# A change to a kernel

A Trainium2 kernel in raw Bass. Each change is traced through the code before it is run; then its result is given, and at the end why.

## The inputs

The reference program's inputs, by name, type and shape:

~~~text
x: float32 [128, 512]
src: int32 [4096]
dst: int32 [4096]
edge_attr_4: float32 [4096, 4]
edge_attr_8: float32 [4096, 8]
L0_gnn_ln1_w: float32 [512]
L0_gnn_ln1_b: float32 [512]
L0_gnn_w_in: float32 [1536, 512]
L0_gnn_b_in: float32 [1536]
L0_gnn_w_out: float32 [512, 512]
L0_gnn_b_out: float32 [512]
L0_gnn_ln2_w: float32 [512]
L0_gnn_ln2_b: float32 [512]
L0_gnn_w1: float32 [2048, 512]
L0_gnn_b1: float32 [2048]
L0_gnn_w2: float32 [512, 2048]
L0_gnn_b2: float32 [512]
L1_gnn_W_up0: float32 [128, 128]
L1_gnn_W_up1: float32 [128, 128]
L1_gnn_W_mlp1: float32 [8, 64]
L1_gnn_W_mlp2: float32 [64, 64]
L1_gnn_W_mlp3: float32 [64, 64]
L1_gnn_W_mlp4: float32 [64, 512]
L1_gnn_W_out0: float32 [256, 128]
L1_gnn_W_out1: float32 [256, 128]
L2_gnn_W1: float32 [512, 1024]
L2_gnn_b1: float32 [1024]
L2_gnn_W2: float32 [1024, 512]
L2_gnn_b2: float32 [512]
L2_gnn_eps: float32 [1]
L3_gnn_W1: float32 [512, 64]
L3_gnn_b1: float32 [64]
L3_gnn_W2: float32 [64, 512]
L3_gnn_b2: float32 [512]
~~~

## The kernel

This version passes the check below. Parts that the changes do not touch are left out, as marked.

~~~python
import concourse.bass as bass
from concourse import mybir
from contextlib import ExitStack
N = 128
D = 512
DB = D // 128
E = 4096
EC = E // 128
SB = 4
SBC = EC // SB
HALF = 512
H = 8
DH = D // H
F0 = 4 * D
F0B = F0 // 128
F2 = 2 * D
F2B = F2 // 128
F3 = 64
MUL = 128
RB = 8
HID = 64
EPS = 1e-5
NEG = -1e9
SILU_2MOM = 1.679177
AVG_NEIGH = 10.0
T_COUNTS, T_SOFT, T_ATTN, T_PROJ, T_NORM2, T_MLP, T_NORM3, T_LIFT = 4, 8, 9, 11, 19, 21, 26, 28
POOL_OH = 10
WARM = 11
UNROLL = 4
PATH_SCALE = SILU_2MOM * HID ** -0.5
LAG = 3
C_BQK, C_BV, C_LN1W, C_LN1B, C_LN2W, C_LN2B = 0, 8, 12, 16, 20, 24
C_B1, C_L2B1, C_EPS, C_Y = 28, 44, 52, 53
C_ALL = C_Y + 4 * EC
def gnn_stack(nc, x_d, cols_d, idx_d, srow_d, feat_d, wm1_d, wm23_d, w4_d, brow_d, b31_d,
              wqk_d, wv_d, wout_d, w1_d, w2_d, wup_d, wo_d, l2w1_d, l2w2_d, l3w1_d, l3w2_d, out_d):
    f32, bf16, f32r, i32 = mybir.dt.float32, mybir.dt.bfloat16, mybir.dt.float32r, mybir.dt.int32
    ALU, ACT, AX = mybir.AluOpType, mybir.ActivationFunctionType, mybir.AxisListType
    ctx = ExitStack()
    with ctx:
        base = (nc.sbuf_base + 63) // 64 * 64
        size = {f32: 4, f32r: 4, i32: 4, bf16: 2}
        def at(name, offset, shape, dt):
            return nc.alloc_sbuf_tensor_at(name, shape, dt, offset=offset)
        cursor = [base]
        def sb(name, shape, dt):
            n = size[dt]
            for s in shape[1:]:
                n *= s
            t = at(name, cursor[0], shape, dt)
            cursor[0] += (n + 63) // 64 * 64
            return t
        o_wqk = cursor[0]
        wqk = sb("wqk", [128, DB, 2 * D], f32)
        l2w1 = at("l2w1", o_wqk, [128, DB, F2], f32)
        o_wv = cursor[0]
        wv = sb("wv", [128, DB, D], f32)
        wout = sb("wout", [128, DB, D], f32)
        oh = at("oh", o_wv, [128, EC, 128], f32r)
        o_w1 = cursor[0]
        w1 = sb("w1", [128, 4, DB, 512], f32)
        o_w2 = cursor[0]
        w2 = sb("w2", [128, F0B, D], f32)
        wup = sb("wup", [128, 2, MUL], f32)
        wo = sb("wo", [128, 4, MUL], f32)
        wm1 = sb("wm1", [2 * RB, 128], f32)
        wm23 = sb("wm23", [128, 2, 128], f32)
        o_w4 = cursor[0]
        w4 = sb("w4", [128, 4 * MUL], f32)
        gsel = [at(f"gsel{i}", o_w4 + i * 512, [128, 128], f32r) for i in range(UNROLL)]
        w4hi = sb("w4hi", [128, 4 * MUL], f32r)
        w4lo = sb("w4lo", [128, 4 * MUL], f32r)
        l3w1 = sb("l3w1", [128, DB, F3], f32)
        l3w2 = sb("l3w2", [F3 + 1, D], f32)
        o_tpw = cursor[0]
        tpw = sb("tpw", [128, EC, 4 * MUL], f32)
        chunk_bytes = 4 * MUL * 4
        stk = [at(f"stk{s}", o_tpw + (26 + 2 * s) * chunk_bytes, [128, 2, HALF], f32r) for s in range(3)]
        stk.append(sb("stk3", [128, 2, HALF], f32r))
        qkT = at("qkT", o_tpw + 20 * chunk_bytes, [128, 8, 128], f32)
        prob = at("prob", o_tpw + 22 * chunk_bytes, [128, H, 128], f32)
        probT = at("probT", o_tpw + 24 * chunk_bytes, [128, H, 128], f32)
        l2w2 = at("l2w2", o_tpw, [128, F2B, D], f32)
        assert F2B == 8
        msg = at("msg", o_tpw + 8 * chunk_bytes, [128, 8, 128], f32)
        msgT = at("msgT", o_tpw + 10 * chunk_bytes, [128, 8, 128], f32)
        hid2T = at("hid2T", o_tpw + 12 * chunk_bytes, [128, F2B, 128], f32)
        hid0T = at("hid0T", o_wqk, [128, F0B, 128], f32)
        feat = at("feat", o_w1, [2 * RB, SB, HALF], f32)
        hid = [at(f"hid{i}", o_w1 + (i + 1) * 4 * SB * HALF, [128, SB, HALF], f32) for i in range(2)]
        ohs = at("ohs", o_w2, [128, EC, 128], bf16)
        ohd = at("ohd", o_w2 + EC * 256, [128, EC, 128], bf16)
        o = o_w1
        ysel = [at(f"ysel{i}", o + i * 1536, [128, 3, 128], f32) for i in range(UNROLL)]
        o += UNROLL * 1536
        tdot = [at(f"tdot{i}", o + i * 512, [128, 128], f32) for i in range(UNROLL)]
        o += UNROLL * 512
        src_i = at("src_i", o, [128, E], i32)
        assert o + 4 * E <= o_w2
        xup_hi = at("xup_hi", o_w2, [128, D], f32r)
        xup_lo = at("xup_lo", o_w2 + 2048, [128, D], f32r)
        o = o_w2 + 4096
        prod = [at(f"prod{i}", o + i * 3072, [128, 6, 128], f32) for i in range(UNROLL)]
        o += UNROLL * 3072
        ac_hi = [at(f"ac_hi{i}", o + i * 2048, [128, 512], f32r) for i in range(UNROLL)]
        o += UNROLL * 2048
        ac_lo = [at(f"ac_lo{i}", o + i * 2048, [128, 512], f32r) for i in range(UNROLL)]
        o += UNROLL * 2048
        assert o <= o_w2 + 4 * F0B * D
        warm = sb("warm", [128, D], bf16)
        cols = sb("cols", [128, C_ALL], f32)
        idx_i = sb("idx_i", [128, 2, EC], i32)
        end_f = sb("end_f", [128, 2, EC], f32)
        brow = sb("brow", [128, 3, D], f32)
        b31 = sb("b31", [128, F3], f32)
        ident = sb("ident", [128, 128], f32)
        iota_row = sb("iota_row", [128, 128], f32)
        iota_rb = sb("iota_rb", [128, 128], bf16)
        iota_p = sb("iota_p", [128, 1], f32)
        neghalf = sb("neghalf", [128, 1], f32)
        nscale = sb("nscale", [128, 1], f32)
# ... lines 122 to 128 left out
        hn = sb("hn", [128, D], f32)
        zn = sb("zn", [128, D], f32)
        xr = sb("xr", [128, D], f32)
        un = sb("un", [128, D], f32)
        hT = sb("hT", [128, DB, 128], f32)
        y0s = sb("y0s", [128, EC], f32)
        stats = sb("stats", [128, 6], f32)
        mv = sb("mv", [128, 2], f32)
        ve = sb("ve", [128, 1], f32)
        rstd = sb("rstd", [128, 1], f32)
        vn = sb("vn", [128, D], f32)
        smax = sb("smax", [128, H], f32)
        ssum = sb("ssum", [128, H], f32)
        srec = sb("srec", [128, H], f32)
        oT = sb("oT", [128, DB, 128], f32)
        r3 = sb("r3", [128, F3 + 1], f32)
        zT = sb("zT", [F3 + 1, 128], f32)
        assert cursor[0] <= nc.sbuf_usable_end, (cursor[0], nc.sbuf_usable_end)
        P = [ctx.enter_context(nc.psum_tensor(f"bank{i}", [128, 512], f32)) for i in range(8)]
        def sem(name):
            return ctx.enter_context(nc.semaphore(name))
        in_x, in_cols, in_idx, in_srow, in_feat, in_wm = (sem(f"in_{n}") for n in ("x", "cols", "idx", "srow", "feat", "wm"))
        in_w4, in_brow, in_wqk, in_wv, in_wout = (sem(f"in_{n}") for n in ("w4", "brow", "wqk", "wv", "wout"))
        in_small = sem("in_small")
        in_w1 = [sem(f"in_w1_{j}") for j in range(4)]
        in_w2 = [sem(f"in_w2_{j}") for j in range(4)]
        in_l2w1, in_l2w2, out_sent = sem("in_l2w1"), sem("in_l2w2"), sem("out_sent")
        consts_ready, iota_cast, zeroed, idx_cast = (
            sem(n) for n in ("consts_ready", "iota_cast", "zeroed", "idx_cast"))
        warm_ready = sem("warm_ready")
        var_ready, rstd_ready, dve_chain = sem("var_ready"), sem("rstd_ready"), sem("dve_chain")
        h_ready, hT_ready, hT_act, hT_dve = sem("h_ready"), sem("hT_ready"), sem("hT_act"), sem("hT_dve")
        rad_mm, rad_act, split_ready, w4_split = sem("rad_mm"), sem("rad_act"), sem("split_ready"), sem("w4_split")
        hi_ready, tpw_mm, tpw_act, tpw_dve = sem("hi_ready"), sem("tpw_mm"), sem("tpw_act"), sem("tpw_dve")
        onehots_pool = sem("onehots_pool")
        onehots, counts_mm, counts_ready = sem("onehots"), sem("counts_mm"), sem("counts_ready")
        qk_mm, v_mm, qk_ready, v_ready = sem("qk_mm"), sem("v_mm"), sem("qk_ready"), sem("v_ready")
        scores_mm, max_ready, exp_ready, prob_ready = sem("scores_mm"), sem("max_ready"), sem("exp_ready"), sem("prob_ready")
        probT_mm, probT_act, probT_dve = sem("probT_mm"), sem("probT_act"), sem("probT_dve")
        o_mm, o_ready, proj_mm, hb_ready, xr_ready = (
            sem("o_mm"), sem("o_ready"), sem("proj_mm"), sem("hb_ready"), sem("xr_ready"))
        up_mm, up_act, up_dve, down_mm, res_ready = sem("up_mm"), sem("up_act"), sem("up_dve"), sem("down_mm"), sem("res_ready")
        lift_mm, lift_hi, lift_ready = sem("lift_mm"), sem("lift_hi"), sem("lift_ready")
        gsel_ready, oh_ready, ysel_ready = sem("gsel_ready"), sem("oh_ready"), sem("ysel_ready")
        y0s_ready, y0_in = sem("y0s_ready"), sem("y0_in")
        t0_ready, ac_ready, ac_rounded, ac_left = sem("t0_ready"), sem("ac_ready"), sem("ac_rounded"), sem("ac_left")
        gathered, t_steps, prod_ready, scattered = sem("gathered"), sem("t_steps"), sem("prod_ready"), sem("scattered")
        msg_dve, msg_act, msgT_mm, msgT_dve, msgT_act = (
            sem("msg_dve"), sem("msg_act"), sem("msgT_mm"), sem("msgT_dve"), sem("msgT_act"))
        l1_mm, l1_done = sem("l1_mm"), sem("l1_done")
        rst_mm, rst_ready, up2_mm, up2_act, up2_dve, down2_mm, hb2_ready = (
            sem(n) for n in ("rst_mm", "rst_ready", "up2_mm", "up2_act", "up2_dve", "down2_mm", "hb2_ready"))
        r3_mm, r3_ready, z3_mm, z3_ready, out_mm, out_ready = (
            sem(n) for n in ("r3_mm", "r3_ready", "z3_mm", "z3_ready", "out_mm", "out_ready"))
        by_dve = (1, 2, 26, 27)
        def taken(c):
            n = sum(1 for k in by_dve if k <= c)
            return (tpw_dve, n) if c in by_dve else (tpw_act, c + 1 - n)
        def path_views(c):
            return (tpw[:, c, :].rearrange("p (q u) -> p q u", q=4), P[4 + c % 4][:, :].rearrange("p (q u) -> p q u", q=4))
        def y_of(c, m):
            return cols[:, bass.ds(C_Y + 4 * c + m, 1)]
        block = ctx.enter_context(nc.Block())
        @block.sync
        def _(sp):
            sp.dma_start(xs[:, :], x_d).then_inc(in_x, 16)
            sp.dma_start(idx_i[:, :, :], idx_d).then_inc(in_idx, 16)
            sp.dma_start(cols[:, :], cols_d).then_inc(in_cols, 16)
            sp.dma_start(w4[:, :], w4_d).then_inc(in_w4, 16)
            sp.dma_start(wqk[:, :, :], wqk_d).then_inc(in_wqk, 16)
            sp.dma_start(wv[:, :, :], wv_d).then_inc(in_wv, 16)
            sp.dma_start(brow[:, :, :], brow_d.partition_broadcast(128)).then_inc(in_brow, 16)
            sp.dma_start(wout[:, :, :], wout_d).then_inc(in_wout, 16)
            sp.dma_start(wup[:, :, :], wup_d).then_inc(in_small, 16)
            sp.dma_start(wo[:, :, :], wo_d).then_inc(in_small, 16)
            sp.dma_start(l3w1[:, :, :], l3w1_d).then_inc(in_small, 16)
            sp.dma_start(l3w2[:, :], l3w2_d).then_inc(in_small, 16)
            sp.dma_start(b31[:, :], b31_d.partition_broadcast(128)).then_inc(in_small, 16)
            sp.wait_ge(rad_mm, 12)
            sp.wait_ge(split_ready, 2 * SB)
            for j in range(4):
                sp.dma_start(w1[:, j, :, :], w1_d[:, j, :, :]).then_inc(in_w1[j], 16)
            sp.wait_ge(counts_mm, 2)
            for j in range(4):
                sp.dma_start(w2[:, 4 * j:4 * j + 4, :], w2_d[:, 4 * j:4 * j + 4, :]).then_inc(in_w2[j], 16)
            sp.wait_ge(up_mm, F0B)
            sp.dma_start(src_i[:, :], srow_d.partition_broadcast(128)).then_inc(in_srow, 16)
            sp.wait_ge(down_mm, 1)
            sp.dma_start(l2w1[:, :, :], l2w1_d).then_inc(in_l2w1, 16)
            sp.wait_ge(prod_ready, F2B)
            sp.dma_start(l2w2[:, :, :], l2w2_d).then_inc(in_l2w2, 16)
            for g in range(2):
                half = slice(g * 256, g * 256 + 256)
                sp.wait_ge(out_ready, g + 1)
                sp.dma_start(out_d[:, half], un[:, half]).then_inc(out_sent, 16)
            sp.wait_ge(out_sent, 32)
        @block.gpsimd
        def _(pool):
            pool.memset(neghalf[:, :], -0.5).then_inc(consts_ready, 1)
            pool.iota(iota_row[:, :], pattern=[[1, 128]], base=0, channel_multiplier=0,
                      allow_small_or_imprecise_dtypes=True).then_inc(consts_ready, 1)
            pool.iota(iota_p[:, :], pattern=[[1, 1]], base=0, channel_multiplier=1,
                      allow_small_or_imprecise_dtypes=True).then_inc(consts_ready, 1)
            pool.memset(ident[:, :], 0.0).then_inc(zeroed, 1)
            pool.wait_ge(zeroed, 1)
            pool.affine_select(out=ident[:, :], in_=ident[:, :], compare_op=ALU.not_equal, fill=1.0,
                               base=0, pattern=[[-1, 128]], channel_multiplier=1).then_inc(consts_ready, 1)
            def root(n):
                pool.wait_ge(var_ready, n)
                pool.tensor_tensor(rstd[:, :], ve[:, :], neghalf[:, :], ALU.pow).then_inc(rstd_ready, 1)
            pool.wait_ge(consts_ready, 4)
            root(1)
            root(2)
            pool.wait_ge(idx_cast, 1)
            for c in range(EC - POOL_OH, EC):
                pool.tensor_scalar(ohd[:, c, :], iota_row[:, :], end_f[:, 1, c:c + 1], None,
                                   ALU.is_equal).then_inc(onehots_pool, 1)
            pool.wait_ge(h_ready, 1)
            pool.wait_ge(in_brow, 16)
            pool.tensor_tensor(un[:, :], hn[:, :], brow[:, 0, :], ALU.add).then_inc(hb_ready, 1)
            pool.tensor_tensor(xs[:, :], xs[:, :], brow[:, 1, :], ALU.add).then_inc(hb_ready, 1)
            root(3)
            pool.wait_ge(xr_ready, 1)
            pool.wait_ge(hb_ready, 2)
            pool.tensor_tensor(xs[:, :], xs[:, :], xr[:, :], ALU.add).then_inc(hb_ready, 1)
            pool.wait_ge(proj_mm, 1)
            for c in range(EC):
                pool.tensor_scalar(oh[:, c, :], iota_row[:, :], end_f[:, 1, c:c + 1], None,
                                   ALU.is_equal).then_inc(oh_ready, 1)
            root(4)
            pool.wait_ge(in_srow, 16)
            pool.wait_ge(w4_split, 1)
            def select(c):
                if c >= UNROLL:
                    pool.wait_ge(gathered, c - UNROLL + 1)
                pool.tensor_scalar(gsel[c % UNROLL][:, :], src_i[:, c * 128:(c + 1) * 128], iota_p[:, :], None,
                                   ALU.is_equal).then_inc(gsel_ready, 1)
            for c in range(UNROLL):
                select(c)
            for c in range(EC):
                b = c % UNROLL
                pool.wait_ge(ac_rounded, c + 1)
                pool.tensor_tensor(ac_lo[b][:, :], prod[b][:, 1:5, :].rearrange("p q u -> p (q u)"), ac_hi[b][:, :],
                                   ALU.subtract).then_inc(ac_left, 1)
                if c + UNROLL < EC:
                    select(c + UNROLL)
            root(5)
            pool.wait_ge(h_ready, 5)
            pool.tensor_tensor(xs[:, :], xs[:, :], brow[:, 2, :], ALU.add).then_inc(hb2_ready, 1)
            pool.wait_ge(rstd_ready, 5)
            pool.tensor_scalar(un[:, :], hn[:, :], rstd[:, :], None, ALU.mult).then_inc(hb2_ready, 1)
            pool.wait_ge(hb2_ready, 2)
            pool.tensor_tensor(xs[:, :], xs[:, :], un[:, :], ALU.add).then_inc(hb2_ready, 1)
            root(6)
        @block.scalar
        def _(act):
            act.dma_start(feat[:, :, :], feat_d).then_inc(in_feat, 16)
            act.dma_start(wm1[:, :], wm1_d).then_inc(in_wm, 16)
            act.dma_start(wm23[:, :, :], wm23_d).then_inc(in_wm, 16)
            act.preload_act_table(ACT.Silu)
            def radial(layer):
                for s in range(SB):
                    act.wait_ge(rad_mm, SB * layer + s + 1)
                    scale = RB ** -0.5 if layer == 0 else SILU_2MOM * HID ** -0.5
                    act.activation(hid[layer % 2][:, s, :], P[4 + s][:, :], ACT.Silu,
                                   scale=scale).then_inc(rad_act, 1)
            def tpw_out(cs):
                for c in cs:
                    if c not in by_dve:
                        act.wait_ge(tpw_mm, c + 1)
                        act.activation(tpw[:, c, :], P[4 + c % 4][:, :], ACT.Copy,
                                       scale=PATH_SCALE).then_inc(tpw_act, 1)
            def xn_out(w, b):
                for j in (2, 3):
                    act.activation(hT[:, j, :], P[1][:, (j - 2) * 128:(j - 1) * 128], ACT.Identity,
                                   scale=cols[:, w + j:w + j + 1],
                                   bias=cols[:, b + j:b + j + 1]).then_inc(hT_act, 1)
            radial(0)
            act.wait_ge(in_cols, 16)
            act.wait_ge(hT_ready, 1)
            xn_out(C_LN1W, C_LN1B)
# ... lines 310 to 319 left out
            for g in range(2):
                act.wait_ge(max_ready, g + 1)
                for b in range(4):
                    s = 4 * g + b
                    act.activation(prob[:, s, :], prob[:, s, :], ACT.Exp, bias=smax[:, s:s + 1],
                                   accum_out=ssum[:, s:s + 1]).then_inc(exp_ready, 1)
            tpw_out(range(1, T_SOFT))
            act.wait_ge(probT_mm, 2)
            act.activation(probT[:, 4:8, :], P[1][:, :], ACT.Copy).then_inc(probT_act, 1)
            tpw_out(range(T_SOFT, T_NORM2))
            act.wait_ge(hT_ready, 2)
            xn_out(C_LN2W, C_LN2B)
            tpw_out(range(T_NORM2, T_MLP))
            for j in range(1, F0B, 2):
                act.wait_ge(up_mm, j + 1)
                act.activation(hid0T[:, j, :], P[j % 3][:, 0:128], ACT.Relu,
                               bias=cols[:, C_B1 + j:C_B1 + j + 1]).then_inc(up_act, 1)
            tpw_out(range(T_MLP, T_NORM3))
            act.wait_ge(hT_ready, 3)
            act.activation(hT[:, 2:4, :], P[1][:, 0:256], ACT.Copy).then_inc(hT_act, 1)
            tpw_out(range(T_NORM3, EC))
            def weigh(c, k, first):
                act.wait_ge(gathered, c + 1)
                act.activation(tdot[k][:, :], P[k][:, 128:256], ACT.Copy, scale=y_of(c, 1)).then_inc(t0_ready, 1)
                if not first:
                    act.wait_ge(scattered, c - UNROLL + 1)
                one = oh[:, bass.ds(c, 1), :].rearrange("p a n -> p (a n)").bitcast(f32)
                for m in range(3):
                    last = act.activation(ysel[k][:, m, :], one, ACT.Copy, scale=y_of(c, m + 1))
                last.then_inc(ysel_ready, 1)
            def rounded(c, k):
                act.wait_ge(ac_ready, c + 1)
                act.activation(ac_hi[k][:, :], prod[k][:, 1:5, :].rearrange("p q u -> p (q u)"),
                               ACT.Copy).then_inc(ac_rounded, 1)
            act.wait_ge(oh_ready, EC)
            for k in range(UNROLL):
                weigh(k, k, True)
                if k >= 1:
                    rounded(k - 1, k - 1)
            with act.Fori(1, EC // UNROLL) as i:
                for k in range(UNROLL):
                    weigh(i * UNROLL + k, k, False)
                    rounded(i * UNROLL + (k - 1), (k - 1) % UNROLL)
            rounded(EC - 1, UNROLL - 1)
            act.wait_ge(scattered, EC)
            act.activation(msg[:, 4:7, :], P[7][:, 0:384], ACT.Copy).then_inc(msg_act, 1)
            act.activation(msg[:, 7, :], P[7][:, 384:512], ACT.Copy, scale=3.0 ** -0.5).then_inc(msg_act, 1)
            act.wait_ge(msgT_mm, 2)
            act.activation(msgT[:, 4:8, :], P[1][:, :], ACT.Copy).then_inc(msgT_act, 1)
            for j in range(1, F2B, 2):
                act.wait_ge(up2_mm, j + 1)
                act.activation(hid2T[:, j, :], P[(1, 2, 4, 5)[j % 4]][:, 0:128], ACT.Relu,
                               bias=cols[:, C_L2B1 + j:C_L2B1 + j + 1]).then_inc(up2_act, 1)
            act.wait_ge(hT_ready, 4)
            act.activation(hT[:, 2:4, :], P[1][:, 0:256], ACT.Copy).then_inc(hT_act, 1)
        @block.vector
        def _(dve):
            chained = [0]
            def link(ins):
                chained[0] += 1
                ins.then_inc(dve_chain, 1)
                dve.wait_ge(dve_chain, chained[0])
            def stat(src):
                link(dve.bn_stats(stats[:, :], src))
                link(dve.bn_aggr(mv[:, :], stats[:, :]))
                dve.tensor_scalar(ve[:, :], mv[:, 1:2], EPS, None, ALU.add).then_inc(var_ready, 1)
            def relu_norm(n):
                stat(xs[:, :])
                link(dve.tensor_scalar(hn[:, :], xs[:, :], mv[:, 0:1], 0.0, ALU.subtract, ALU.max))
                dve.wait_ge(rstd_ready, n)
                ins = dve.tensor_scalar(hn[:, :], hn[:, :], rstd[:, :], None, ALU.mult)
                ins.then_inc(h_ready, 1)
            def relu_center():
                stat(xs[:, :])
                dve.tensor_scalar(hn[:, :], xs[:, :], mv[:, 0:1], 0.0, ALU.subtract, ALU.max).then_inc(h_ready, 1)
            def affine_norm(src, n):
                stat(src)
                dve.wait_ge(rstd_ready, n)
                dve.tensor_scalar(zn[:, :], src, mv[:, 0:1], rstd[:, :], ALU.subtract, ALU.mult)\
                   .then_inc(h_ready, 1)
            def tpw_out(cs):
                for c in cs:
                    if c not in by_dve:
                        continue
                    dve.wait_ge(tpw_mm, c + 1)
                    if c < T_MLP:
                        dve.tensor_scalar(tpw[:, c, :], P[4 + c % 4][:, :], PATH_SCALE, None,
                                          ALU.mult).then_inc(tpw_dve, 1)
                    else:
                        w, q = path_views(c)
                        dve.tensor_scalar(w[:, 1:3, :], q[:, 1:3, :], y0s[:, c:c + 1], None, ALU.mult)
                        dve.tensor_scalar(w[:, 0:4:3, :], q[:, 0:4:3, :], PATH_SCALE, None, ALU.mult).then_inc(tpw_dve, 1)
            def times_y0(c):
                dve.wait_ge(*taken(c))
                dve.tensor_scalar(tpw[:, c, 128:384], tpw[:, c, 128:384], cols[:, C_Y + 4 * c:C_Y + 4 * c + 1], None,
                                  ALU.mult).then_inc(y0_in, 1)
            dve.memset(warm[:, :], 0.0).then_inc(warm_ready, 1)
            dve.wait_ge(in_x, 16)
            relu_norm(1)
            dve.wait_ge(h_ready, 1)
            affine_norm(hn[:, :], 2)
            dve.wait_ge(consts_ready, 4)
            link(dve.tensor_copy(iota_rb[:, :], iota_row[:, :]))
            dve.wait_ge(in_idx, 16)
            dve.tensor_copy(end_f[:, :, :], idx_i[:, :, :]).then_inc(idx_cast, 1)
            dve.wait_ge(idx_cast, 1)
            def onehot(k, t, cs):
                for c in cs:
                    dve.tensor_scalar(t[:, c, :], iota_rb[:, :], end_f[:, k, c:c + 1], None,
                                      ALU.is_equal).then_inc(onehots, 1)
            onehot(0, ohs, range(12))
            dve.wait_ge(in_cols, 16)
            dve.wait_ge(hT_ready, 1)
            for j in (0, 1):
                dve.tensor_scalar(hT[:, j, :], P[0][:, j * 128:(j + 1) * 128],
                                  cols[:, C_LN1W + j:C_LN1W + j + 1], cols[:, C_LN1B + j:C_LN1B + j + 1],
                                  ALU.mult, ALU.add).then_inc(hT_dve, 1)
            dve.tensor_scalar(y0s[:, :], cols[:, C_Y:C_Y + 4 * EC:4], PATH_SCALE, None, ALU.mult).then_inc(y0s_ready, 1)
            dve.wait_ge(in_w4, 16)
            link(dve.tensor_copy(w4hi[:, :], w4[:, :]))
            dve.tensor_tensor(w4lo[:, :], w4[:, :], w4hi[:, :], ALU.subtract).then_inc(w4_split, 1)
            onehot(0, ohs, range(12, EC))
            onehot(1, ohd, range(EC - POOL_OH))
# ... lines 443 to 450 left out
            for g in range(2):
                dve.wait_ge(qk_mm, g + 1)
                dve.tensor_tensor(qkT[:, 4 * g:4 * g + 4, :],
                                  P[2 + g][:, :].rearrange("p (b n) -> p b n", b=4),
                                  cols[:, C_BQK + 4 * g:C_BQK + 4 * g + 4].unsqueeze(2).broadcast_to([128, 4, 128]),
                                  ALU.add).then_inc(qk_ready, 1)
            dve.wait_ge(counts_mm, 1)
            link(dve.tensor_tensor(adj[:, :], P[1][:, 0:128], ident[:, :], ALU.add))
            dve.tensor_scalar(eps1[:, :], cols[:, C_EPS:C_EPS + 1], 1.0, None, ALU.add).then_inc(dve_chain, 1)
            link(dve.tensor_scalar(mask[:, :], adj[:, :], 0.5, NEG, ALU.is_lt, ALU.mult))
            chained[0] += 1
# ... lines 462 to 464 left out
            for g in range(2):
# ... lines 466 to 471 left out
                link(dve.tensor_reduce(smax[:, 4 * g:4 * g + 4], prob[:, 4 * g:4 * g + 4, :], AX.X, ALU.max))
                dve.tensor_scalar(smax[:, 4 * g:4 * g + 4], smax[:, 4 * g:4 * g + 4], -1.0, None,
                                  ALU.mult).then_inc(max_ready, 1)
            tpw_out(range(0, T_SOFT))
            dve.wait_ge(counts_mm, 2)
            dve.tensor_tensor(cnt_ds[:, :], P[0][:, 0:128], ident[:, :], ALU.add).then_inc(counts_ready, 1)
            for g in range(2):
                dve.wait_ge(exp_ready, 4 * g + 4)
                link(dve.reciprocal(srec[:, 4 * g:4 * g + 4], ssum[:, 4 * g:4 * g + 4]))
                for b in range(4):
                    s = 4 * g + b
                    dve.tensor_scalar(prob[:, s, :], prob[:, s, :], srec[:, s:s + 1], None,
                                      ALU.mult).then_inc(prob_ready, 1)
            dve.wait_ge(probT_mm, 1)
# ... lines 486 to 521 left out
            dve.scalar_tensor_tensor(out=xup_lo[:, :], in0=P[2][:, :], scalar=nscale[:, :], in1=xup_hi[:, :],
                                     op0=ALU.mult, op1=ALU.subtract).then_inc(lift_ready, 1)
            def messages(c, k, first):
                g, p, t = P[k], prod[k], tdot[k]
                w = tpw[:, bass.ds(c, 1), :].rearrange("p a (q u) -> p (a q) u", q=4)
# ... lines 527 to 566 left out
            dve.wait_ge(rstd_ready, 5)
            dve.tensor_scalar(cnt_n[:, :], cnt_sd[:, :], rstd[:, :], None, ALU.mult).then_inc(h_ready, 1)
            dve.wait_ge(rst_mm, 1)
            dve.tensor_copy(hT[:, :, :], P[0][:, :].rearrange("p (b n) -> p b n", b=4)).then_inc(rst_ready, 1)
# ... lines 571 to 584 left out
            link(dve.scalar_tensor_tensor(out=r3[:, 0:F3], in0=P[2][:, 0:F3], scalar=rstd[:, :], in1=b31[:, :],
                                          op0=ALU.mult, op1=ALU.add))
            dve.tensor_scalar(r3[:, 0:F3], r3[:, 0:F3], 0.0, None, ALU.max).then_inc(r3_ready, 1)
            dve.wait_ge(z3_mm, 1)
            dve.tensor_copy(zT[:, :], P[4][0:F3 + 1, 0:128]).then_inc(z3_ready, 1)
# ... lines 590 to 594 left out
        def _(pe):
            def transposes(src, n, dsts, signal):
                for j in range(n):
                    last = pe.transpose(dsts[j], src[j], ident[:, :])
                last.then_inc(signal, 1)
            def radial(layer):
                for s in range(SB):
                    if layer == 0:
                        pe.matmul(P[4 + s][:, :], wm1[:, :], feat[:, s, :], start=True, stop=True).then_inc(rad_mm, 1)
                    else:
                        pe.wait_ge(rad_act, SB * (layer - 1) + s + 1)
                        pe.matmul(P[4 + s][:, :], wm23[:, layer - 1, :], hid[(layer - 1) % 2][:, s, :],
                                  start=True, stop=True).then_inc(rad_mm, 1)
            def paths(cs):
                for c in cs:
                    s, half, col = c // SBC, c % SBC // 4, c % 4 * 128
                    if c >= 4:
                        pe.wait_ge(*taken(c - 4))
                    h = stk[s][:, half, col:col + 128]
                    pe.matmul(P[4 + c % 4][:, :], h, w4hi[:, :], start=True, stop=False)
                    pe.matmul(P[4 + c % 4][:, :], h, w4lo[:, :], start=False, stop=True).then_inc(tpw_mm, 1)
            def counts(bank, a, b):
                for c in range(EC):
                    last = pe.matmul(bank[:, 0:128], a[:, c, :], b[:, c, :], start=c == 0, stop=c == EC - 1)
                last.then_inc(counts_mm, 1)
            def blocks(src):
                return [src[:, j * 128:(j + 1) * 128] for j in range(4)]
            two_banks = [P[j // 2][:, (j % 2) * 128:(j % 2 + 1) * 128] for j in range(4)]
            pe.wait_ge(warm_ready, 1)
            for _ in range(WARM):
                pe.matmul(P[0][:, :], warm[:, 0:128], warm[:, :], start=True, stop=True)
            pe.wait_ge(in_feat, 16)
            pe.wait_ge(in_wm, 32)
            radial(0)
            pe.wait_ge(consts_ready, 4)
# ... lines 630 to 636 left out
            for b in range(8):
                for j in range(DB):
                    last = pe.matmul(P[2 + b // 4][:, b % 4 * 128:(b % 4 + 1) * 128], wqk[:, j, b * 128:(b + 1) * 128],
                                     hT[:, j, :], start=j == 0, stop=j == DB - 1)
                if b % 4 == 3:
                    last.then_inc(qk_mm, 1)
            pe.wait_ge(in_wv, 16)
            for j in range(DB):
                last = pe.matmul(P[0][:, :], hT[:, j, :], wv[:, j, :], start=j == 0, stop=j == DB - 1)
            last.then_inc(v_mm, 1)
            pe.wait_ge(onehots, 2 * EC - POOL_OH)
# ... lines 648 to 650 left out
            for g in range(2):
                rows = slice(64 * g, 64 * g + 64)
                for b in range(4):
                    last = pe.matmul(P[2 + g][:, b * 128:(b + 1) * 128], qkT[rows, b, :], qkT[rows, 4 + b, :],
                                     start=True, stop=True)
                last.then_inc(scores_mm, 1)
            pe.wait_ge(w4_split, 1)
            pe.wait_ge(split_ready, 2 * SB)
            paths(range(0, T_COUNTS))
# ... lines 660 to 669 left out
            for g in range(2):
# ... lines 671 to 674 left out
                for b in range(4):
                    h = 2 * b + g
                    last = pe.matmul(P[2][64 * g:64 * g + 64, b * 128:(b + 1) * 128], vn[:, h * DH:(h + 1) * DH],
                                     probT[:, 4 * g + b, :], start=True, stop=True)
            last.then_inc(o_mm, 1)
            paths(range(T_ATTN, T_PROJ))
            pe.wait_ge(o_ready, 1)
            pe.wait_ge(in_wout, 16)
            for j in range(DB):
                last = pe.matmul(P[3][:, :], oT[:, j, :], wout[:, j, :], start=j == 0, stop=j == DB - 1)
            last.then_inc(proj_mm, 1)
            paths(range(T_PROJ, T_NORM2))
# ... lines 687 to 691 left out
            def down(j):
                if j % 4 == 0:
                    pe.wait_ge(in_w2[j // 4], 16)
                if j % 2:
                    pe.wait_ge(up_act, j // 2 + 1)
                else:
                    pe.wait_ge(up_dve, j // 2 + 1)
                return pe.matmul(P[3][:, :], hid0T[:, j, :], w2[:, j, :], start=j == 0, stop=j == F0B - 1)
            for f in range(F0B):
                if f % 4 == 0:
                    pe.wait_ge(in_w1[f // 4], 16)
                for j in range(DB):
                    last = pe.matmul(P[f % 3][:, 0:128], w1[:, f // 4, j, f % 4 * 128:(f % 4 + 1) * 128],
                                     hT[:, j, :], start=j == 0, stop=j == DB - 1, skip_group_check=True)
                last.then_inc(up_mm, 1)
                if f >= 2:
                    down(f - 2)
            down(F0B - 2)
            down(F0B - 1).then_inc(down_mm, 1)
            paths(range(T_MLP, T_NORM3))
            pe.wait_ge(in_small, 80)
            pe.wait_ge(h_ready, 4)
            views = [hn[:, 0:128]] + [hn[:, 128 + m:512:3] for m in range(3)]
            transposes(views, 4, two_banks, hT_ready)
            paths(range(T_NORM3, T_LIFT))
            pe.wait_ge(hT_act, 5)
            pe.wait_ge(hT_dve, 5)
            for j in range(4):
                last = pe.matmul(P[2][:, j * 128:(j + 1) * 128], hT[:, j, :], wup[:, min(j, 1), :], start=True, stop=True)
            last.then_inc(lift_mm, 1)
            paths(range(T_LIFT, EC))
            pe.wait_ge(lift_ready, 1)
            def gather(c, k, first):
                pe.wait_ge(gsel_ready, c + 1)
                if not first:
                    pe.wait_ge(prod_ready, c - UNROLL + 1)
                pe.matmul(P[k][:, :], gsel[k][:, :], xup_hi[:, :], start=True, stop=False)
                pe.matmul(P[k][:, :], gsel[k][:, :], xup_lo[:, :], start=False, stop=True).then_inc(gathered, 1)
            def scatter(c, k):
                p, first, last = prod[k], c == 0, c == EC - 1
                pe.wait_ge(ysel_ready, c + 1)
                pe.wait_ge(prod_ready, c + 1)
                for m in range(3):
                    pe.matmul(P[7][:, m * 128:(m + 1) * 128], ysel[k][:, m, :], p[:, 0, :],
                              start=first and m == 0, stop=last, skip_group_check=True)
                pe.matmul(P[7][:, 384:512], oh[:, c, :].bitcast(f32), p[:, 5, :], start=False, stop=last,
                          skip_group_check=True)
                pe.wait_ge(ac_rounded, c + 1)
                pe.matmul(P[6][:, :], oh[:, c, :], ac_hi[k][:, :], start=first, stop=False,
                          skip_group_check=True)
                pe.wait_ge(ac_left, c + 1)
                pe.matmul(P[6][:, :], oh[:, c, :], ac_lo[k][:, :], start=False, stop=last,
                          skip_group_check=True).then_inc(scattered, 1)
            pe.wait_ge(oh_ready, EC)
            for c in range(EC + LAG):
                if c == LAG:
                    pe.wait_ge(*taken(EC - 2))
                    pe.wait_ge(*taken(EC - 1))
                if c < EC:
# ... lines 751 to 763 left out
            for n, (j, ja) in enumerate(((0, 7), (4, 1), (5, 2), (6, 3))):
                g = 0 if n == 0 else 2
                pe.matmul(P[4][:, n * 128:(n + 1) * 128], msgT[:, j, :], wo[:, g, :], start=True, stop=False)
                last = pe.matmul(P[4][:, n * 128:(n + 1) * 128], msgT[:, ja, :], wo[:, g + 1, :], start=False, stop=True)
            last.then_inc(l1_mm, 1)
            pe.wait_ge(h_ready, 6)
            for j in range(DB):
                last = pe.matmul(P[0][:, j * 128:(j + 1) * 128], hn[:, j * 128:(j + 1) * 128], cnt_n[:, :],
                                 start=True, stop=True)
            last.then_inc(rst_mm, 1)
            pe.wait_ge(rst_ready, 1)
# ... lines 775 to 777 left out
            def down2(j):
                if j % 2:
                    pe.wait_ge(up2_act, j // 2 + 1)
                else:
                    pe.wait_ge(up2_dve, j // 2 + 1)
                return pe.matmul(P[3][:, :], hid2T[:, j, :], l2w2[:, j, :], start=j == 0, stop=j == F2B - 1)
            for f in range(F2B):
                for j in range(DB):
                    last = pe.matmul(P[(1, 2, 4, 5)[f % 4]][:, 0:128], l2w1[:, j, f * 128:(f + 1) * 128], hT[:, j, :],
                                     start=j == 0, stop=j == DB - 1, skip_group_check=True)
                last.then_inc(up2_mm, 1)
                if f >= 2:
# ... lines 790 to 795 left out
            pe.wait_ge(hT_act, 6)
            for j in range(DB):
                last = pe.matmul(P[2][:, 0:F3], hT[:, j, :], l3w1[:, j, :], start=j == 0, stop=j == DB - 1)
            last.then_inc(r3_mm, 1)
            pe.wait_ge(r3_ready, 2)
            pe.matmul(P[4][0:F3 + 1, 0:128], r3[:, :], cnt_ds[:, :], start=True, stop=True).then_inc(z3_mm, 1)
            pe.wait_ge(z3_ready, 1)
            for g in range(2):
                pe.matmul(P[5 + g][:, 0:256], zT[:, :], l3w2[:, g * 256:g * 256 + 256],
                          start=True, stop=True).then_inc(out_mm, 1)
def kernel(**inputs):
    import numpy as np
# ... lines 808 to 811 left out
    def per_partition(v):
        return v.reshape(-1, 128).T
    def k_major(w):
        return w.reshape(-1, 128, w.shape[1]).transpose(1, 0, 2)
    def twice(w):
        r, c = w.shape
        t = np.zeros((2 * r, 2 * c), w.dtype)
        t[:r, :c] = w
        t[r:, c:] = w
        return t
# ... lines 822 to 824 left out
    y = a['edge_attr_4'].reshape(EC, 128, 4).transpose(1, 0, 2).reshape(128, 4 * EC)
    w2b = np.concatenate([a['L3_gnn_W2'], a['L3_gnn_b2'][None]], 0)
    arrays = {
        'x': a['x'],
        'cols': np.concatenate([per_partition(b_in[:2 * D]), per_partition(b_in[2 * D:]),
                                per_partition(a['L0_gnn_ln1_w']), per_partition(a['L0_gnn_ln1_b']),
                                per_partition(a['L0_gnn_ln2_w']), per_partition(a['L0_gnn_ln2_b']),
                                per_partition(a['L0_gnn_b1']), per_partition(a['L2_gnn_b1']),
                                np.broadcast_to(a['L2_gnn_eps'], (128, 1)), y], 1),
        'idx': np.stack([src.reshape(EC, 128).T, dst.reshape(EC, 128).T], 1),
        'srow': src,
        'feat': a['edge_attr_8'].reshape(SB, 2, HALF, RB).transpose(1, 3, 0, 2).reshape(2 * RB, SB, HALF),
        'wm1': twice(a['L1_gnn_W_mlp1']),
        'wm23': np.stack([twice(a['L1_gnn_W_mlp2']), twice(a['L1_gnn_W_mlp3'])], 1),
# ... lines 839 to 843 left out
        'wout': k_major(a['L0_gnn_w_out'].T),
        'w1': k_major(a['L0_gnn_w1'].T).reshape(128, DB, 4, 512).transpose(0, 2, 1, 3),
        'w2': k_major(a['L0_gnn_w2'].T),
        'wup': np.stack([a['L1_gnn_W_up0'], a['L1_gnn_W_up1']], 1),
# ... lines 848 to 855 left out
    args = [nc.dram_tensor(k, v.shape, _mybir.dt.from_np(v.dtype), kind="ExternalInput").ap() for k, v in arrays.items()]
    out = nc.dram_tensor("out", (N, D), _mybir.dt.float32, kind="ExternalOutput").ap()
# ... lines 858 to 861 left out
~~~

## The check

Each version is built for the chip and then run in the instruction-level simulator with its race detector on. The run must end, and the outputs must be finite and agree with the reference within bounds. A version can fail by a data race, a semaphore race, a deadlock, NaN or inf, wrong values, a read of memory that it has not written, or a refusal by the build. The simulator fills memory that was never written with NaN and refuses most reads of bytes that still belong to an earlier tile. The race detector takes semaphore waits and drains, with what follows from them, as order. Queue order serves between TensorE's matmuls and transposes, except in the row-tile case below; on another engine it does not order a compute instruction's write after an earlier compute instruction's read, whatever the distance. It also counts as data races, when nothing orders them, two engines on one PSUM bank and 32-partition quadrant, reads included; two matmuls from different row tiles of one tiling mode into one bank and quadrant; and two Pool instructions in which different Q7 cores both read or both write the same 16 partitions, the cores being counted from each operand's start partition. A wait on an engine's compute instruction covers its earlier compute instructions. Most reads of SBUF or PSUM bytes last written under another tensor's name are refused, padding included.

## Change 1, to the kernel above

~~~diff
--- before.py
+++ after.py
@@ -65,9 +65,7 @@
         wo = sb("wo", [128, 4, MUL], f32)
         wm1 = sb("wm1", [2 * RB, 128], f32)
         wm23 = sb("wm23", [128, 2, 128], f32)
-        o_w4 = cursor[0]
         w4 = sb("w4", [128, 4 * MUL], f32)
-        gsel = [at(f"gsel{i}", o_w4 + i * 512, [128, 128], f32r) for i in range(UNROLL)]
         w4hi = sb("w4hi", [128, 4 * MUL], f32r)
         w4lo = sb("w4lo", [128, 4 * MUL], f32r)
         l3w1 = sb("l3w1", [128, DB, F3], f32)
@@ -86,17 +84,20 @@
         msgT = at("msgT", o_tpw + 10 * chunk_bytes, [128, 8, 128], f32)
         hid2T = at("hid2T", o_tpw + 12 * chunk_bytes, [128, F2B, 128], f32)
         hid0T = at("hid0T", o_wqk, [128, F0B, 128], f32)
+        assert 4 * 128 * (F0B + EC // 2) <= 4 * DB * 2 * D
+        o_src = (o_wqk + 4 * 128 * F0B, o_w1)
+        src_i = [at(f"src_i{g}", o_src[g], [128, E // 2], i32) for g in range(2)]
+        gsel = [at(f"gsel{g}", o_src[g], [128, EC // 2, 128], f32r) for g in range(2)]
         feat = at("feat", o_w1, [2 * RB, SB, HALF], f32)
         hid = [at(f"hid{i}", o_w1 + (i + 1) * 4 * SB * HALF, [128, SB, HALF], f32) for i in range(2)]
         ohs = at("ohs", o_w2, [128, EC, 128], bf16)
         ohd = at("ohd", o_w2 + EC * 256, [128, EC, 128], bf16)
-        o = o_w1
+        o = o_w1 + 4 * 128 * (EC // 2)
         ysel = [at(f"ysel{i}", o + i * 1536, [128, 3, 128], f32) for i in range(UNROLL)]
         o += UNROLL * 1536
         tdot = [at(f"tdot{i}", o + i * 512, [128, 128], f32) for i in range(UNROLL)]
         o += UNROLL * 512
-        src_i = at("src_i", o, [128, E], i32)
-        assert o + 4 * E <= o_w2
+        assert o <= o_w2
         xup_hi = at("xup_hi", o_w2, [128, D], f32r)
         xup_lo = at("xup_lo", o_w2 + 2048, [128, D], f32r)
         o = o_w2 + 4096
@@ -147,7 +148,8 @@
         P = [ctx.enter_context(nc.psum_tensor(f"bank{i}", [128, 512], f32)) for i in range(8)]
         def sem(name):
             return ctx.enter_context(nc.semaphore(name))
-        in_x, in_cols, in_idx, in_srow, in_feat, in_wm = (sem(f"in_{n}") for n in ("x", "cols", "idx", "srow", "feat", "wm"))
+        in_x, in_cols, in_idx, in_feat, in_wm = (sem(f"in_{n}") for n in ("x", "cols", "idx", "feat", "wm"))
+        in_srow = [sem(f"in_srow_{g}") for g in range(2)]
         in_w4, in_brow, in_wqk, in_wv, in_wout = (sem(f"in_{n}") for n in ("w4", "brow", "wqk", "wv", "wout"))
         in_small = sem("in_small")
         in_w1 = [sem(f"in_w1_{j}") for j in range(4)]
@@ -211,9 +213,12 @@
             sp.wait_ge(counts_mm, 2)
             for j in range(4):
                 sp.dma_start(w2[:, 4 * j:4 * j + 4, :], w2_d[:, 4 * j:4 * j + 4, :]).then_inc(in_w2[j], 16)
+            sp.wait_ge(qk_mm, 2)
+            sp.dma_start(src_i[0][:, :], srow_d[0:E // 2].partition_broadcast(128)).then_inc(in_srow[0], 16)
             sp.wait_ge(up_mm, F0B)
-            sp.dma_start(src_i[:, :], srow_d.partition_broadcast(128)).then_inc(in_srow, 16)
+            sp.dma_start(src_i[1][:, :], srow_d[E // 2:E].partition_broadcast(128)).then_inc(in_srow[1], 16)
             sp.wait_ge(down_mm, 1)
+            sp.wait_ge(gathered, EC // 2)
             sp.dma_start(l2w1[:, :, :], l2w1_d).then_inc(in_l2w1, 16)
             sp.wait_ge(prod_ready, F2B)
             sp.dma_start(l2w2[:, :, :], l2w2_d).then_inc(in_l2w2, 16)
@@ -255,23 +260,21 @@
             for c in range(EC):
                 pool.tensor_scalar(oh[:, c, :], iota_row[:, :], end_f[:, 1, c:c + 1], None,
                                    ALU.is_equal).then_inc(oh_ready, 1)
+            def select(c):
+                g, i = divmod(c, EC // 2)
+                pool.tensor_scalar(gsel[g][:, i, :], src_i[g][:, i * 128:(i + 1) * 128], iota_p[:, :], None, ALU.is_equal).then_inc(gsel_ready, 1)
+            pool.wait_ge(in_srow[0], 16)
+            for c in range(EC // 2):
+                select(c)
             root(4)
-            pool.wait_ge(in_srow, 16)
-            pool.wait_ge(w4_split, 1)
-            def select(c):
-                if c >= UNROLL:
-                    pool.wait_ge(gathered, c - UNROLL + 1)
-                pool.tensor_scalar(gsel[c % UNROLL][:, :], src_i[:, c * 128:(c + 1) * 128], iota_p[:, :], None,
-                                   ALU.is_equal).then_inc(gsel_ready, 1)
-            for c in range(UNROLL):
-                select(c)
+            pool.wait_ge(in_srow[1], 16)
             for c in range(EC):
                 b = c % UNROLL
                 pool.wait_ge(ac_rounded, c + 1)
                 pool.tensor_tensor(ac_lo[b][:, :], prod[b][:, 1:5, :].rearrange("p q u -> p (q u)"), ac_hi[b][:, :],
                                    ALU.subtract).then_inc(ac_left, 1)
-                if c + UNROLL < EC:
-                    select(c + UNROLL)
+                if c % 2 == 0:
+                    select(EC // 2 + c // 2)
             root(5)
             pool.wait_ge(h_ready, 5)
             pool.tensor_tensor(xs[:, :], xs[:, :], brow[:, 2, :], ALU.add).then_inc(hb2_ready, 1)
@@ -338,9 +341,10 @@
             act.wait_ge(hT_ready, 3)
             act.activation(hT[:, 2:4, :], P[1][:, 0:256], ACT.Copy).then_inc(hT_act, 1)
             tpw_out(range(T_NORM3, EC))
-            def weigh(c, k, first):
+            def first_product(c, k):
                 act.wait_ge(gathered, c + 1)
                 act.activation(tdot[k][:, :], P[k][:, 128:256], ACT.Copy, scale=y_of(c, 1)).then_inc(t0_ready, 1)
+            def weigh(c, k, first):
                 if not first:
                     act.wait_ge(scattered, c - UNROLL + 1)
                 one = oh[:, bass.ds(c, 1), :].rearrange("p a n -> p (a n)").bitcast(f32)
@@ -353,11 +357,15 @@
                                ACT.Copy).then_inc(ac_rounded, 1)
             act.wait_ge(oh_ready, EC)
             for k in range(UNROLL):
+                first_product(k, k)
+                if k == 1:
+                    rounded(0, 0)
                 weigh(k, k, True)
-                if k >= 1:
+                if k >= 2:
                     rounded(k - 1, k - 1)
             with act.Fori(1, EC // UNROLL) as i:
                 for k in range(UNROLL):
+                    first_product(i * UNROLL + k, k)
                     weigh(i * UNROLL + k, k, False)
                     rounded(i * UNROLL + (k - 1), (k - 1) % UNROLL)
             rounded(EC - 1, UNROLL - 1)
@@ -725,8 +733,9 @@
                 pe.wait_ge(gsel_ready, c + 1)
                 if not first:
                     pe.wait_ge(prod_ready, c - UNROLL + 1)
-                pe.matmul(P[k][:, :], gsel[k][:, :], xup_hi[:, :], start=True, stop=False)
-                pe.matmul(P[k][:, :], gsel[k][:, :], xup_lo[:, :], start=False, stop=True).then_inc(gathered, 1)
+                sel = gsel[c // (EC // 2)][:, c % (EC // 2), :]
+                pe.matmul(P[k][:, :], sel, xup_hi[:, :], start=True, stop=False)
+                pe.matmul(P[k][:, :], sel, xup_lo[:, :], start=False, stop=True).then_inc(gathered, 1)
             def scatter(c, k):
                 p, first, last = prod[k], c == 0, c == EC - 1
                 pe.wait_ge(ysel_ready, c + 1)
~~~

### Trace

1. The hunks in order.
- The per-slot `gsel[i]` over `w4` goes; `w4` keeps its own bytes.
- `src_i` and `gsel` become two halves each, sharing offsets `o_src = (o_wqk + 8192, o_w1)`. `ysel` and `tdot` move up by 8192 bytes.
- `in_srow` becomes two semaphores.
- SP sends half 0 after `qk_mm` 2 and half 1 after `up_mm` 16. `l2w1` additionally waits for `gathered` 16.
- Pool does selects 0..15 before `root(4)`, then one select on each even trip of the `ac_lo` loop. The waits on `w4_split` and on `gathered` go.
- ACT splits `first_product` from `weigh`, and `rounded(0, 0)` moves ahead of `weigh(1)`.
- PE reads `gsel[c // 16][:, c % 16, :]`.

2. Layout. `wqk` holds 4*1024*4 = 16384 bytes. `hid0T` takes 16*128*4 = 8192 of them, and half 0 of `src_i` takes 2048*4 = 8192, ending exactly at 16384; the assert compares 16384 with 16384. In the `w1` area of 32768 bytes, half 1 takes 0..8191, `ysel` 8192..14335 and `tdot` 14336..16383. `assert o <= o_w2` holds. No allocation from the cursor grows.

3. Does the DMA of half 0 overwrite `wqk` while it is read? The b = 7 group carries `last.then_inc(qk_mm, 1)` with the second increment, and SP runs `sp.wait_ge(qk_mm, 2)`. The Trainium skill (TensorE page) states that matmuls start and end in program order, so all reads of `wqk` are done. `hid0T` lies in the other 8192 bytes. Closed.

4. Does half 1 hit `w1`, `feat` or `hid`? `sp.wait_ge(up_mm, F0B)` covers all 16 up groups, which are the last readers of `w1`. `feat` and `hid` were already replaced by `w1`, behind `rad_mm` 12 and `split_ready`. The new `ysel` and `tdot` writes follow `act.wait_ge(gathered, c + 1)`, and PE issues the first gather after those up groups. Closed.

5. In-place select. `select(i)` reads `src_i[g]` bytes i*512..i*512+511 and writes the same bytes under `gsel[g]`. Input and output both have 4-byte elements at the same positions, and each Q7 core handles its own 16 partitions. Select i+1 reads the next 512 bytes, still under the name `src_i`. PE reads only under the name `gsel`, after `gsel_ready`. The DMA waits are `pool.wait_ge(in_srow[0], 16)` before select 0 and `pool.wait_ge(in_srow[1], 16)` before select 16. Each chunk is used once, so no reuse wait is needed. The dropped `w4_split` wait guarded only bytes of `w4`, which `gsel` no longer touches.

6. `l2w1` overwrites `gsel[0]` and `hid0T`. `down_mm` 1 covers `hid0T`. `gathered` 16 covers gathers 0..15, each of which followed its own select through `gsel_ready`. Closed. SP then waits for `prod_ready` 8, which does not depend on `l2w1`.

7. Early waits on Pool. Selects 0..15 follow the `oh` loop and need `in_srow[0]`, so SP must pass `counts_mm` 2 and `qk_mm` 2. Those counts belong to PE phases ahead of `proj_mm`, which Pool has already waited for. `root(4)` only moves later. No cycle is printed here.

8. `gsel_ready` against the gathers. The first 16 selects give 16. In the loop, `if c % 2 == 0: select(EC // 2 + c // 2)` comes after `pool.wait_ge(ac_rounded, c + 1)`.
- Pool trip 0: needs `ac_rounded` 1, does select 16, count 17.
- Pool trip 2: needs `ac_rounded` 3, select 17, count 18.
- Pool trip 16: needs `ac_rounded` 17, select 24, count 25.
- Pool trip 28: needs `ac_rounded` 29, select 30, count 31.
- Pool trip 30: needs `ac_rounded` 31, select 31, count 32.
In general gather 16+j needs `gsel_ready` 17+j, which needs `ac_rounded` 2j+1.

9. When does ACT deliver `ac_rounded` 2j+1? In the prologue, k = 0 gives `first_product(0)` and `weigh(0)`; k = 1 gives `first_product(1)`, `rounded(0)`, `weigh(1)`; k = 2 gives `first_product(2)`, `weigh(2)`, `rounded(1)`; k = 3 gives `first_product(3)`, `weigh(3)`, `rounded(2)`. No `rounded` is missed or repeated. In the Fori, each trip is `first_product(c)`, `weigh(c)`, `rounded(c - 1)`. So `ac_rounded` 2j+1, from `rounded(2j)`, comes after `first_product(2j + 1)`, whose wait is `gathered >= 2j + 2`. That means gather 2j+1 must be complete.

10. Is gather 16+j therefore dependent on itself or on a later gather? It needs gather 2j+1 finished.
- j = 0: gather 16 needs gather 1. Fine.
- j = 8: gather 24 needs gather 17. Fine.
- j = 14: gather 30 needs gather 29. Fine.
- j = 15: gather 31 needs gather 31. This is a cycle.

11. The cycle in the printed lines, at the last chunk:
- PE, gather 31: `pe.wait_ge(gsel_ready, c + 1)`, value 32.
- Pool raises `gsel_ready` to 32 only by select 31, on trip c = 30, behind `pool.wait_ge(ac_rounded, 31)`.
- ACT raises `ac_rounded` to 31 only by `rounded(30, 2)`, at i = 7, k = 3, the third call of that trip.
- The first call of that trip is `first_product(31, 3)`, with `act.wait_ge(gathered, 32)`.
- `gathered` reaches 32 only at the second matmul of gather 31.
ACT runs its waits in its own stream order, so `rounded(30)` cannot pass the wait in `first_product(31)`.

12. Could another source break it? The total of `gsel_ready` is 16 + 16 = 32, so the last increment is indispensable; `gathered` gets one increment per gather, 32 in all. The PE loop body around the gather is partly left out, but the wait inside `gather` is printed and its value is fixed by c. Scatter placement cannot supply select 31. Before the change, select 31 sat on trip 27 and needed only `rounded(27)`, reached after gather 28, so no cycle existed there.

13. Remaining places. `ac_hi[k]` reuse: `rounded(4)` follows `weigh(5)`, which waits for `scattered` 2, so scatter 0 is done. `ac_lo` in Pool follows `ac_rounded`, hence the same wait. `tdot[k]` is rewritten after gather c, which PE issues after `prod_ready` c-3. The DVE body of `messages` is partly left out, and the split leaves ACT's `first_product` before its `ysel` writes as before. No earlier fault appears.

14. Weighing. Steps 2 to 7 and 13 show no race, unwritten read or illegal operand. Step 11 is a circular wait among PE, Pool and ACT at chunk 31, independent of timing. The forecast is that the run proceeds through gather 30 and then stops, with PE on `gsel_ready` 32, Pool on `ac_rounded` 31 and ACT on `gathered` 32.

Verdict before the run: it deadlocks (chance of passing: 3 in 100).

### Result

The version deadlocked.

~~~text
DeadlockException: Deadlock detected!
simulate(): machine quiescent with 13 timeline(s) still parked — deadlock:
  Core 0: PL waits for ACT, ACT waits for PE, PE waits for PL.
  The program has branches, so an instruction said to be still to come may never run.
  Core 0: PL is stuck at I-350 (TensorTensor, kernel.py:274): ac_rounded (Sem179) is 30 and must be >= 31. ACT I-570 (Activation, kernel.py:356) adds 1 on each pass of its loop, and ACT is stuck in that loop at I-2245; 4 more instructions would add to it.
  Core 0: ACT is stuck at I-2245 (FusedRegOps, just before kernel.py:346): gathered (Sem181) is 31 and must be >= 32. PE I-2082 (Matmult, kernel.py:738) would add 1, but comes 2 instruc
~~~

## Trying a fix

Step 11 holds. PL waits at `ac_rounded` 30 for 31 before select 31; ACT waits at `gathered` 31 for 32 in `first_product(31, 3)`; PE's part is cut off after its pending Matmult. Selects 16 to 31 must run earlier: one on each of trips 0 to 15.

~~~diff
--- before.py
+++ after.py
@@ -274,6 +274,6 @@
                 pool.tensor_tensor(ac_lo[b][:, :], prod[b][:, 1:5, :].rearrange("p q u -> p (q u)"), ac_hi[b][:, :],
                                    ALU.subtract).then_inc(ac_left, 1)
-                if c % 2 == 0:
-                    select(EC // 2 + c // 2)
+                if c < EC // 2:
+                    select(EC // 2 + c)
             root(5)
             pool.wait_ge(h_ready, 5)
~~~

Gather 16+j now needs `ac_rounded` j+1, hence gather j+1 at ACT, always an earlier one; select 31 needs only `ac_rounded` 16. The total of `gsel_ready` stays 16 + 16 = 32, and each select still follows `in_srow[1]` and writes its own chunk. No byte or semaphore is added. What remains is a fault behind the deadlock, in the end of the kernel or in left-out lines; the printed reuse waits show none. Chance of passing: 93 in 100.

The patched version passed the check.

The run confirms that the ring is gone and that no second fault follows in the simulator; the patched version was not run on a chip. The patch cures the fault. It gives up the even pacing, since trips 16 to 31 now select nothing. "Selects 16 to 31 must run earlier" is too wide: select 16 stays on trip 0, and only select 31 had to move. "each select still follows `in_srow[1]`" holds for selects 16 to 31; selects 0 to 15 follow `in_srow[0]`. By the printed lines, calling `select` before the wait on `ac_rounded` in each even trip would also break the ring (not run).

## Why change 1 failed

The deciding rule comes from the code: each engine's stream runs its waits in order, and no other increment exists. The earlier kernel put select 31 on trip 27, which needed only gather 28. The Trainium skill's page on debugging hangs lists unsatisfiable semaphore waits as a cause of hangs, so a chip would hang too (not run).

The trace in hindsight. The forecast was right. Steps 10 and 11 decided it, and both hold. Step 7 (the place of `counts_mm` 2) and the `messages` remark in step 13 rest partly on left-out lines. The patched version keeps the layout, the in-place selects and the DMA waits of steps 2 to 6, so the simulator finds no fault there; that settles nothing about a chip.

To carry over. When production of a buffer is spread over the trips of a loop that itself waits on the consumer's progress, write each item's trip number, the last above all, against the count it needs, and check that no wait on which its production depends, on any engine, needs that item's own consumer or a later one.
